# A change to a kernel

A Trainium2 kernel in raw Bass. Each change is traced through the code before it is run; then its result is given, and at the end why.

## The inputs

From the reference program:

~~~python
kernel_name = 'mk_gnn_ffn_d2_gnn_r32_2df3e9'
~~~

The reference program's inputs, by name, type and shape:

~~~text
x: float32 [3125, 256]
src: int32 [53125]
dst: int32 [53125]
edge_weight1: float32 [53125, 1]
L0_gnn_Wq: float32 [256, 256]
L0_gnn_Wk: float32 [256, 256]
L0_gnn_Wv: float32 [256, 256]
L0_gnn_Wp: float32 [256, 256]
L0_gnn_bp: float32 [256]
L0_gnn_ln1_g: float32 [256]
L0_gnn_ln1_b: float32 [256]
L0_gnn_ln2_g: float32 [256]
L0_gnn_ln2_b: float32 [256]
L0_gnn_W1: float32 [256, 1024]
L0_gnn_b1: float32 [1024]
L0_gnn_W2: float32 [1024, 256]
L0_gnn_b2: float32 [256]
L0_ffn_router_w: float32 [8, 256]
L0_ffn_w1: float32 [8, 256, 256]
L0_ffn_b1: float32 [8, 256]
L0_ffn_w2: float32 [8, 256, 256]
L0_ffn_b2: float32 [8, 256]
L1_gnn_W0: float32 [256, 256]
L1_gnn_b0: float32 [256]
L1_gnn_g0: float32 [256]
L1_gnn_beta0: float32 [256]
L1_gnn_W1: float32 [256, 256]
L1_gnn_b1: float32 [256]
L1_gnn_g1: float32 [256]
L1_gnn_beta1: float32 [256]
L1_ffn_Wr: float32 [256, 8]
L1_ffn_br: float32 [8]
L1_ffn_ln_g: float32 [8, 256]
L1_ffn_ln_b: float32 [8, 256]
L1_ffn_W1: float32 [8, 256, 1024]
L1_ffn_b1: float32 [8, 1024]
L1_ffn_W2: float32 [8, 1024, 256]
L1_ffn_b2: float32 [8, 256]
~~~

## The kernel

This version passes the check below. Parts that the changes do not touch are left out, as marked.

~~~python
import math
import numpy as np
import concourse.bass as bass
from concourse import mybir
from contextlib import ExitStack
F32 = mybir.dt.float32
F16 = mybir.dt.float16
F32R = mybir.dt.float32r
I32 = mybir.dt.int32
U16 = mybir.dt.uint16
ALU = mybir.AluOpType
ACT = mybir.ActivationFunctionType
# ... lines 13 to 22 left out
GT = 2
GTURN = 8
# ... lines 25 to 39 left out
GK = -(-(NT * -(-ET // GT) + 2 * GTURN) // P)
# ... lines 41 to 44 left out
KVW = QW + D
# ... lines 46 to 81 left out
F_KBASE = F_GRPW + GK * NT
F_END = F_KBASE + NW
def constants():
    c = np.zeros((P, C_END), np.float32)
    p = np.arange(P)
    c[:, C_IDENT:C_IDENT + P] = np.eye(P)
    c[:, C_IOTA:C_IOTA + P] = p
    c[:, C_TRI:C_TRI + P] = p[:, None] < p[None, :]
    c[:, C_ONES:C_ONES + P] = 1
    c[:, C_WBASE:C_WBASE + NT + 1] = P * np.arange(NT + 1)
    row = p[:, None] + P * np.arange(NT)
    c[:, C_VALID:C_VALID + NT] = row < N
    trash = np.where(row[:, :, None] < N, 0, NSLOT + row[:, :, None] - (NT - 1) * P + P * np.arange(TOPK))
    c[:, C_TRASH:C_TRASH + NT * TOPK] = trash.reshape(P, -1)
    c[:, C_RANK:C_RANK + NT * NEXP] = np.tile(NEXP - np.arange(NEXP), NT)
    c[:, C_WCOL] = p
    c[:, C_COUNT:C_COUNT + NO + 1] = np.arange(NO + 1)
    c[:, C_GROUP:C_GROUP + NGRP] = GN * np.arange(NGRP) + GN - 1
    c[:, C_NEAR:C_NEAR + NGRP] = P - (GN * np.arange(NGRP) + GN - 1)
    c[:, C_UNIT:C_UNIT + UNITS] = UNIT_LO[:UNITS]
    return c
def edge_constants():
    c = np.zeros((P, F_END), np.float32)
    c[:, F_TILE1:F_TILE1 + ETP] = np.arange(ETP) + 1
    c[:, F_TILER:F_TILER + ETP] = ETP - np.arange(ETP)
    c[:, F_GRP:F_GRP + GK] = np.arange(P)[:, None] * GK + np.arange(GK)
    c[:, F_GRPW:F_GRPW + GK * NT] = np.tile(np.arange(NT), GK)
    c[:, F_KBASE:F_KBASE + NW] = P * np.arange(NW)
    return c
class Chain:
    def __init__(self, eng, sem):
        self.eng, self.sem, self.n = eng, sem, 0
    def __call__(self, ins):
        ins.then_inc(self.sem, 1)
        self.n += 1
        self.eng.wait_ge(self.sem, self.n)
def over_tiles(eng, step, count=NT):
    step(0, 0, 0, True, False)
    step(1, 1, 0, True, False)
    with eng.Fori(1, (count - 1) // 2) as i:
        step(2 * i, 0, i, False, False)
        step(2 * i + 1, 1, i, False, False)
    step(count - 1, 0, (count - 1) // 2, False, True)
def over_tiles_by_four(eng, step):
    for b in range(4):
        step(b, b, 0, True, False)
    with eng.Fori(1, NT // 4) as i:
        for b in range(4):
            step(4 * i + b, b, i, False, False)
    step(NT - 1, 0, NT // 4, False, True)
def over_pairs(eng, pairs, step):
    step(0, 0, 0, True, False)
    step(1, 1, 0, True, False)
    with eng.Fori(1, pairs) as i:
        step(2 * i, 0, i, False, False)
        step(2 * i + 1, 1, i, False, False)
def over_odd(eng, pairs, step):
    step(0, 0, 0, True, False)
    step(1, 1, 0, True, False)
    step(2, 0, 1, False, False)
    with eng.Fori(1, pairs) as i:
        step(2 * i + 1, 1, i, False, False)
        step(2 * i + 2, 0, i + 1, False, False)
def wait_if(eng, sem, value):
    if not isinstance(value, int) or value > 0:
        eng.wait_ge(sem, value)
def recycle_semaphores(nc):
    nums = sorted(set(nc.released_uncleared_semaphores))
    runs = []
    for n in nums:
        if runs and runs[-1][1] == n:
            runs[-1][1] = n + 1
        else:
            runs.append([n, n + 1])
    with nc.Block() as block:
        @block.gpsimd
        def _(pool):
            for lo, hi in runs:
                pool.sem_clear(range(lo, hi))
def own_or_first(n):
# ... lines 162 to 168 stand in the diff
    return bass.ds(i, n)
def column(ap, n):
    return ap[:, at(n)]
def finish_ln(k, tag):
    nc, ST = k["nc"], k["ST"]
    with ExitStack() as s:
        tmp = s.enter_context(nc.sbuf_tensor("ln_tmp" + tag, [P, 5, NT + 1], F32))
        msum, diff, m2, sq, std = (tmp[:, j, :] for j in range(5))
        var = k["VAR"][:]
        step = s.enter_context(nc.semaphore("ln_step" + tag))
        var_ready = s.enter_context(nc.semaphore("ln_var_ready" + tag))
        std_ready = s.enter_context(nc.semaphore("ln_std_ready" + tag))
        block = s.enter_context(nc.Block())
        @block.vector
        def _(dve):
            link = Chain(dve, step)
            dve.tensor_tensor(msum, ST[:, :, 1], ST[:, :, 4], ALU.add).then_inc(step, 1)
            dve.tensor_tensor(diff, ST[:, :, 1], ST[:, :, 4], ALU.subtract).then_inc(step, 1)
            link.n = 2
            link(dve.tensor_tensor(m2, ST[:, :, 2], ST[:, :, 5], ALU.add))
            link(dve.tensor_tensor(sq, diff, diff, ALU.mult))
            link(dve.tensor_scalar(m2, m2, 1.0 / D, None, ALU.mult))
            dve.scalar_tensor_tensor(out=var, in0=sq, scalar=0.25, in1=m2, op0=ALU.mult,
                                     op1=ALU.add).then_inc(var_ready, 1)
            dve.wait_ge(std_ready, 1)
            link(dve.reciprocal(k["RSTD"][:], std))
            link(dve.scalar_tensor_tensor(out=k["NMR"][:], in0=msum, scalar=-0.5, in1=k["RSTD"][:],
                                          op0=ALU.mult, op1=ALU.mult))
        @block.scalar
        def _(act):
            act.wait_ge(var_ready, 1)
            act.activation(std, var, ACT.Sqrt, bias=k["EPSC"][:, 0:1]).then_inc(std_ready, 1)
def front(k):
    nc, a, C, ST, X, QX = k["nc"], k["a"], k["C"], k["ST"], k["X"], k["QX"]
    TC = ETP // TCH
    PARTS = ((0, 6), (6, 15), (15, NT))
    HR = 4
    ident, ones = C[:, C_IDENT:C_IDENT + P], C[:, C_ONES:C_ONES + P]
    with ExitStack() as s:
        def sb(name, shape, dt=F32):
            return s.enter_context(nc.sbuf_tensor(name, shape, dt))
        def sem(name):
            return s.enter_context(nc.semaphore(name))
        dsti = sb("dst_int", [P, ETP], I32)
        nfirst, nspan, ncnt = sb("nar_first", [NW, 1]), sb("nar_span", [NW, 1], I32), sb("nar_cnt", [NW, 1])
        nspanf = sb("nar_span_f", [NW, 1])
        nrows = sb("nar_rhs", [NW, 2, NW])
        ntab, ninc, nzero = sb("nar_table", [1, 2, NW]), sb("nar_inc", [1, 2, NW // 2]), sb("nar_zero", [1, NW])
        nfrom, nto = sb("nar_from", [NW, 1]), sb("nar_to", [NW, 1])
        wlo, whi = sb("win_lo", [TC, TCH]), sb("win_hi", [TC, TCH])
        dlo, dhi = sb("diag_lo", [TC, TCH, TC]), sb("diag_hi", [TC, TCH, TC])
        ge, both = sb("win_ge", [NW, ETP]), sb("win_both", [NW, ETP])
        last1, firstr = sb("last_plus1", [NW, 1]), sb("first_rev", [NW, 1])
        span, cnt = sb("win_span", [NT, 1]), sb("win_cnt", [NT, 1])
        spani, cnti = sb("win_span_i", [NT, 1], I32), sb("win_cnt_i", [NT, 1], I32)
        both2 = sb("win_rhs", [NT, 2, NT])
        ws = sb("win_start_cnt", [P, 2, NT])
        zero = sb("win_zero", [P, NT])
        cinc, base = sb("win_cinc", [P, NT]), sb("win_base", [P, NT])
        big = sb("grp_big", [P, GK, NT])
        wv, tv = sb("grp_w", [P, GK]), sb("grp_t", [P, GK])
        table = sb("grp_table", [P, GK], I32)
        pairf, pairi = sb("pair_f", [1, 1]), sb("pair_i", [1, 1], I32)
        w = sb("qkv_w", [P, KD, 3 * D])
        ln = sb("ln_tmp0", [P, 5, NT + 1])
        hs = [sb(f"h_row{b}", [P, D]) for b in range(HR)]
        hT = [sb(f"hT{b}", [P, KD, P]) for b in range(2)]
        kv = [sb(f"kv_out{b}", [P, KVW]) for b in range(HR)]
        sq = [sb(f"qk_square{b}", [P, 2 * D]) for b in range(HR)]
        norm = sb("qk_norm", [P, NT, 2 * HEADS])
        srcf, quarter, dlow = sb("src_f", [P, ETP]), sb("src_quarter", [P, ETP]), sb("dst_window", [P, ETP])
        count, countf, nought, smod, key = k["COUNT"], k["COUNTF"], k["NOUGHT"], k["SMOD"], k["KEY"]
        pD = s.enter_context(nc.psum_tensor("p_dst", [P, 4 * P], F32))
        pLo = s.enter_context(nc.psum_tensor("p_lo", [NW, 4 * P], F32))
        pHi = s.enter_context(nc.psum_tensor("p_hi", [NW, 4 * P], F32))
        pT = s.enter_context(nc.psum_tensor("p_hT", [P, 4, P], F32))
        pQ = [s.enter_context(nc.psum_tensor(f"p_q{b}", [P, 2 * D], F32)) for b in range(2)]
        pKV = [s.enter_context(nc.psum_tensor(f"p_kv{b}", [P, 2 * D], F32)) for b in range(2)]
        pN, pW = pD[:, 0:2 * NW], pD[:, 2 * NW:2 * NW + 2 * NT]
        edge_const_in = sem("edge_const_in")
# ... lines 249 to 313 left out
        def _(dve):
# ... lines 315 to 407 left out
            link(dve.scalar_tensor_tensor(out=span[:], in0=last1[0:NT, :], scalar=float(GT - 1 - ETP),
                                          in1=firstr[0:NT, :], op0=ALU.add, op1=ALU.add))
            link(dve.tensor_scalar(spani[:], span[:], 0.0, None, ALU.max))
            link(dve.tensor_scalar(cnti[:], spani[:], GT.bit_length() - 1, None, ALU.arith_shift_right))
# ... lines 412 to 433 left out
            link(dve.scalar_tensor_tensor(out=base[:], in0=base[:], scalar=-float(GT), in1=ws[:, 0, :],
# ... lines 435 to 451 left out
            link(dve.scalar_tensor_tensor(out=tv[:], in0=grp, scalar=float(GT), in1=tv[:],
# ... lines 453 to 458 left out
            link(dve.tensor_scalar(pairi[:], cinc[0:1, NT - 1:NT], float(GTURN - 1), None, ALU.add))
            link(dve.tensor_scalar(k["GTURNS"][:], pairi[:], GTURN.bit_length() - 1, None, ALU.arith_shift_right))
# ... lines 461 to 586 left out
def adjacency(k):
# ... lines 588 to 590 left out
    with ExitStack() as s:
        def sb(name, shape, dt=F32):
            return s.enter_context(nc.sbuf_tensor("adj_" + name, shape, dt))
        def sem(name):
            return s.enter_context(nc.semaphore("adj_" + name))
# ... lines 596 to 635 left out
        def _(dve):
            link = Chain(dve, step)
            for b in range(2):
                dve.sem_inc(used[b], 1)
# ... lines 640 to 664 left out
            link(dve.tensor_scalar(runs[:, 0:1], k["GTURNS"][:], float(GTURN), -1.0, ALU.mult, ALU.add))
            link(dve.memset(runs[:, 1:2], float(GT - 1)))
# ... lines 667 to 675 left out
        def _(pe):
            def window(w, b, i):
                p = b % 2
                _, m, v0 = chunks_of(pe, ENG.PE, w)
                def add_nothing(first):
                    for c in range(2):
                        mm = pe.matmul(pA[p][:, c, 4 * P - 1:4 * P], nought[:], count[:, 0:1], start=first, stop=not first)
                    return mm
                pe.wait_ge(evicted, w + 1)
                add_nothing(True)
                with pe.Fori(0, m) as j:
                    for n in range(CHUNK):
                        if n == CHUNK - 1:
                            pe.wait_ge(last_made[p], v0 + j + 1)
                        elif n < 2 or n == 3:
                            pe.wait_ge(made[p], (v0 + j) * (CHUNK // 2) + (n + 1) // 2 + 1)
                        for c in range(2):
                            mm = pe.matmul(pA[p][:, c, 0:QS // 2], ohk[p][:, n, :],
                                           ohs[p][:, n, c * (QS // 2):(c + 1) * (QS // 2)], start=False, stop=False)
                    mm.then_inc(used[p], 1)
                add_nothing(False).then_inc(summed, 1)
            over_windows(pe, window)
        @block.scalar
        def _(act):
            act.sem_inc(evicted, 2)
            for b in range(TURN):
                act.sem_inc(stored[b], 16)
            def last_onehot(w, b):
                p = b % 2
                f, m, v0 = chunks_of(act, ENG.Activation, w)
                with act.Fori(0, m) as j:
                    t = nc.s_assert_within(f + CHUNK * j + CHUNK - 1, 0, ETP + CHUNK - 1,
                                           skip_runtime_bounds_check_because=WITHIN)
                    act.wait_ge(used[p], v0 + j + 1)
                    act.activation(far[p][:], countf[:], ACT.Square, scale=-1.0,
                                   bias=column(smod, t)).then_inc(far_ready[p], 1)
                    act.wait_ge(far_ready[p], v0 + j + 1)
                    act.activation(ohs[p][:, CHUNK - 1, :], far[p][:], ACT.Relu, bias=C[:, C_ONES:C_ONES + 1],
                                   scale=-1.0).then_inc(last_made[p], 1)
            def evict(w, b, turn):
                act.wait_ge(stored[b], 16 * turn + 16)
                act.wait_ge(summed, w + 1)
                act.copy(out[b][:].rearrange("p (c s) -> p c s", c=2), pA[b % 2][:, :, 0:QS // 2]).then_inc(evicted, 1)
            act.wait_ge(all_ready, 1)
            act.activation(bound[:, 0:2], mostall[:, 0:2], ACT.Sqrt).then_inc(root_ready, 1)
            last_onehot(0, 0)
            with act.Fori(0, NW // TURN - 1) as i:
                for b in range(TURN):
                    last_onehot(TURN * i + b + 1, (b + 1) % TURN)
                    evict(TURN * i + b, b, i)
            for w in range(NW - TURN, NW):
                if w + 1 < NW:
                    last_onehot(w + 1, (w + 1) % TURN)
                evict(w, w % TURN, w // TURN)
def normalise(eng, k, out, rows, n):
    return eng.tensor_scalar(out, rows, column(k["RSTD"], n), column(k["NMR"], n), ALU.mult, ALU.add)
def heads(ap):
    return ap.rearrange("p (h c) -> p h c", c=HD + 1)
def group_of(nc, engine, table, u):
    packed, = table_values(nc, engine, table, u, [GPACK * (NT + 1) - 1])
    why = "the chip computed the table within these bounds"
    return (nc.s_assert_within(packed & (GPACK - 1), 0, ET, skip_runtime_bounds_check_because=why),
            nc.s_assert_within(packed >> (GPACK.bit_length() - 1), 0, NT, skip_runtime_bounds_check_because=why))
def attention_edges(k):
    nc, a, C, QX, ACC = k["nc"], k["a"], k["C"], k["QX"], k["ACC"]
    ident, where = C[:, C_IDENT:C_IDENT + P], k["WHERE"]
    ENG = mybir.EngineType
    RING = GTURN
    SOON = RING - 1
    with ExitStack() as s:
        def sb(name, shape, dt=F32):
            return s.enter_context(nc.sbuf_tensor(name, shape, dt))
        def sem(name):
            return s.enter_context(nc.semaphore(name))
        kv = [sb(f"kv_pair{r}", [P, GT, KVW]) for r in range(RING)]
        idx = [sb(f"gather_idx{r}", [P, GT], I32) for r in range(RING)]
        spare = k["R"][:].rearrange("p n d -> p (n d)")
        oh = [spare[:, GT * P * r:GT * P * (r + 1)].rearrange("p (j q) -> p j q", q=P) for r in range(RING)]
        dist = [sb(f"dst_distance{q}", [P, GT, P]) for q in range(2)]
        oht = [sb(f"onehot_turned{q}", [P, GT, P]) for q in range(2)]
        prod = sb("qk_prod", [P, GT, QW])
        red = [sb(f"qk_sum{q}", [P, GT, HEADS]) for q in range(2)]
        wv = [spare[:, GT * (P * RING + VWC * v):GT * (P * RING + VWC * (v + 1))].rearrange("p (j c) -> p j c", c=VWC)
              for v in range(4)]
# ... lines 760 to 766 stand in the diff
                                                      sem("wv_ready"))
        sums_ready, acc_done, dist_ready = sem("pair_sums_ready"), sem("acc_done"), sem("dist_ready")
        block = s.enter_context(nc.Block())
        def over_pairs_of_tiles(eng, step):
            turns = eng.value_load(k["GTURNS"][0:1, 0:1], min_val=2, max_val=NG // GTURN - 1)
            for r in range(RING):
                step(r, r, 0, True)
            with eng.Fori(1, turns) as i:
                for r in range(RING):
                    step(RING * i + r, r, i, False)
            return turns
        @block.gpsimd
# ... lines 779 to 788 stand in the diff
            def weigh(u, r):
                dve.wait_ge(exp_ready, u + 1)
                dve.tensor_tensor(wv[r % 4][:, :, 0:D].rearrange("p j (h c) -> p j h c", c=HD),
                                  kv[r][:, :, QW:KVW].rearrange("p j (h c) -> p j h c", c=HD),
                                  wv[r % 4][:, :, D:VW].unsqueeze(3).to_broadcast([P, GT, HEADS, HD]),
                                  ALU.mult).then_inc(wv_ready, 1)
            def fetch(u, r):
                t, _ = group_of(nc, ENG.DVE, k["GROUPS"], u)
                dve.tensor_copy(idx[r][:], k["SRC"][:, at(t, GT)]).then_inc(idx_ready, 1)
            def accumulate(u, q, sums, before):
                _, w = group_of(nc, ENG.DVE, k["GROUPS"], u)
                dve.wait_ge(sums_ready, sums)
                dve.wait_ge(acc_done, before)
                dve.tensor_tensor(ACC[:, at(w), :], ACC[:, at(w), :], pA[q][:, 0:VWC].unsqueeze(1),
# ... lines 803 to 809 stand in the diff
                if not (first and r == 0):
                    weigh(u - 1, (r - 1) % RING)
                fetch(u + SOON, (r + SOON) % RING)
                dve.wait_ge(prod_ready, u + 1)
                wait_if(dve, exp_ready, u - 1)
                dve.tensor_reduce(red[q][:].rearrange("p j h -> p (j h)"),
                                  prod[:].rearrange("p j (h c) -> p (j h) c", c=HD + 1), AX.X,
                                  ALU.add).then_inc(red_ready, 1)
                if not (first and r < 3):
                    accumulate(u - 3, 1 - q, u, u + 1)
            for v in range(4):
                dve.memset(wv[v][:, :, VW:VWC], 1.0)
            dve.sem_inc(acc_done, 4)
            for u in range(SOON):
                fetch(u, u)
            n = over_pairs_of_tiles(dve, step)
            weigh(RING * n - 1, RING - 1)
            accumulate(RING * n - 3, 1, RING * n, RING * n + 1)
            accumulate(RING * n - 2, 0, RING * n + 1, RING * n + 2)
            accumulate(RING * n - 1, 1, RING * n + 2, RING * n + 3)
        @block.scalar
        def _(act):
            def onehots(u, r, q):
                t, w = group_of(nc, ENG.Activation, k["GROUPS"], u)
                wait_if(act, oh_ready, u - 1)
                for j in range(GT):
                    ins = act.activation(dist[q][:, j, :], where[:, at(w), :].squeeze(1), ACT.Square, scale=-1.0,
                                         bias=column(k["DST"], t + j))
                ins.then_inc(dist_ready, 1)
                act.wait_ge(dist_ready, u + 1)
                wait_if(act, sums_ready, u - 5)
                act.activation(oh[r][:], dist[q][:], ACT.Relu, bias=C[:, C_ONES:C_ONES + 1],
                               scale=-1.0).then_inc(oh_ready, 1)
            def copy_turned(u, q):
                act.wait_ge(turned, u + 1)
                wait_if(act, q_ready, u - 1)
                act.copy(oht[q][:], pT[q][:, 0:GT, :]).then_inc(oht_ready, 1)
            def step(u, r, i, first):
                q = r % 2
                t, _ = group_of(nc, ENG.Activation, k["GROUPS"], u)
                copy_turned(u + 2, q)
                act.wait_ge(red_ready, u + 1)
                wait_if(act, sums_ready, u - 1)
                for j in range(GT):
                    ins = act.activation(wv[r % 4][:, j, D:VW], red[q][:, j, :], ACT.Exp, scale=1.0 / math.sqrt(HD),
                                         bias=column(k["BIAS"], t + j))
                ins.then_inc(exp_ready, 1)
                onehots(u + 4, (r + 4) % RING, q)
            act.activation(red[0][:, 0, 0:1], k["EPSC"][:], ACT.Exp)
            onehots(0, 0, 0)
            onehots(1, 1, 1)
            copy_turned(0, 0)
            copy_turned(1, 1)
            onehots(2, 2, 0)
            onehots(3, 3, 1)
            over_pairs_of_tiles(act, step)
        @block.tensor
        def _(pe):
            def turn(u, r, q):
                pe.wait_ge(oh_ready, u + 1)
                wait_if(pe, oht_ready, u - 1)
                for j in range(GT):
                    mm = pe.transpose(pT[q][:, j, :], oh[r][:, j, :], ident)
                mm.then_inc(turned, 1)
            def spread_q(u, q):
                _, w = group_of(nc, ENG.PE, k["GROUPS"], u)
                pe.wait_ge(oht_ready, u + 1)
                wait_if(pe, prod_ready, u - 1)
                for j in range(GT):
                    mm = pe.matmul(pQ[q][:, j, 0:QW], oht[q][:, j, :], QX[:, at(w), :].squeeze(1), start=True,
                                   stop=True)
                mm.then_inc(q_ready, 1)
            def sum_up(u, r, q, weighed):
                pe.wait_ge(wv_ready, weighed)
                pe.wait_ge(acc_done, u + 3)
                for j in range(GT):
                    mm = pe.matmul(pA[q][:, 0:VWC], oh[r][:, j, :], wv[r % 4][:, j, :], start=(j == 0), stop=(j == GT - 1))
                mm.then_inc(sums_ready, 1)
            def step(u, r, i, first):
                q = r % 2
                spread_q(u + 2, q)
                turn(u + 3, (r + 3) % RING, 1 - q)
                if not (first and r < 2):
                    sum_up(u - 2, (r - 2) % RING, q, u - 1)
            pe.sem_inc(sums_ready, 2)
# ... lines 895 to 902 left out
def attention_max(k):
# ... lines 904 to 906 left out
    with ExitStack() as s:
        def sb(name, shape, dt=F32):
            return s.enter_context(nc.sbuf_tensor("amax_" + name, shape, dt))
        def sem(name):
            return s.enter_context(nc.semaphore("amax_" + name))
        idx, kv = sb("idx", [P, 1], I32), sb("kv", [P, KVW])
# ... lines 913 to 919 left out
        idx_ready, tally, kv_in = sem("idx_ready"), sem("tally"), k["amax_kv_in"]
# ... lines 921 to 924 left out
        def over_edge_tiles(eng, step_of):
            groups = eng.value_load(k["MAXRUNS"][0:1, 0:1], min_val=1, max_val=NG)
            tiles = eng.value_load(k["MAXRUNS"][0:1, 1:2], min_val=1, max_val=GT)
            with eng.Fori(0, groups) as g:
                with eng.Fori(0, tiles) as j:
                    step_of(GT * g + j, g, j)
        @block.gpsimd
        def _(pool):
            def tile(v, g, j):
                t, _ = group_of(nc, mybir.EngineType.Pool, k["GROUPS"], g)
                pool.wait_ge(tile_done, v + 1)
                pool.sem_inc(tally, 1)
                pool.tensor_copy(idx[:], k["SRC"][:, at(t + j)]).then_inc(idx_ready, 1)
                pool.wait_ge(idx_ready, v + 1)
                pool.sem_inc(tally, 1)
                pool.indirect_dma_start(kv[:], None, a["kv"], bass.IndirectOffsetOnAxis(
                    ap=idx[:, 0:1], axis=0)).then_inc(kv_in, 16)
            over_edge_tiles(pool, tile)
        @block.vector
        def _(dve):
            STEPS = 7
            def tile(v, g, j):
# ... lines 947 to 952 left out
                dve.sem_inc(oh_ready, 1)
# ... lines 954 to 956 left out
                dve.wait_ge(kv_in, 16 * v + 16)
# ... lines 958 to 969 left out
                dve.sem_inc(tile_done, 1)
            dve.sem_inc(tile_done, 1)
            dve.memset(most[:], -FAR).then_inc(step, 1)
            dve.wait_ge(step, 1)
            dve.sem_inc(step, -1)
# ... lines 975 to 991 left out
def attention_out(k):
    nc, a, C, X, ACC, R, ST = k["nc"], k["a"], k["C"], k["X"], k["ACC"], k["R"], k["ST"]
    ident = C[:, C_IDENT:C_IDENT + P]
    with ExitStack() as s:
        def sb(name, shape, dt=F32):
            return s.enter_context(nc.sbuf_tensor(name, shape, dt))
        def sem(name):
            return s.enter_context(nc.semaphore(name))
# ... lines 1000 to 1015 left out
        def _(dve):
# ... lines 1017 to 1025 left out
            def step(n, b, i, first, last):
# ... lines 1027 to 1032 left out
                if not first or b:
# ... lines 1034 to 1049 left out
        def _(act):
            def step(n, b, i, first, last):
# ... lines 1052 to 1056 left out
        def _(pe):
# ... lines 1058 to 1063 left out
            def step(n, b, i, first, last):
# ... lines 1065 to 1074 left out
def ffn_blocks(k, ln2):
# ... lines 1076 to 1087 left out
    with ExitStack() as s:
        def sb(what, shape, dt=F32):
            return s.enter_context(nc.sbuf_tensor("ffn" + what, shape, dt))
        def sem(what):
            return s.enter_context(nc.semaphore("ffn" + what))
# ... lines 1093 to 1123 left out
        def _(dve):
# ... lines 1125 to 1140 left out
            def step(j, b, i, first, last):
# ... lines 1142 to 1208 left out
        def _(act):
            def step(j, b, i, first, last):
                if not first:
# ... lines 1212 to 1231 left out
        def _(pe):
# ... lines 1233 to 1239 left out
            def step(j, b, i, first, last):
# ... lines 1241 to 1266 left out
        def sem(name):
            return stack.enter_context(nc.semaphore(tag + name))
# ... lines 1269 to 1410 left out
def moe_route(k, layer):
# ... lines 1412 to 1415 left out
    with ExitStack() as s:
        def sb(name, shape, dt=F32):
            return s.enter_context(nc.sbuf_tensor(tag + name, shape, dt))
        def sem(name):
            return s.enter_context(nc.semaphore(tag + name))
# ... lines 1421 to 1423 left out
        m1, m2, rank, wsum = (sb(n, [P, NT]) for n in ("first", "second", "rank", "wsum"))
        member, cum, slot = sb("member", bytok), k["RUN"], sb("slot", byexp)
        before = sb("before", bytok)
# ... lines 1427 to 1533 left out
class Order:
    def __init__(self, k, stack, tag, p_keys, p_rows):
# ... lines 1536 to 1545 left out
        self.first, self.by = sb("first_tile", [1, NB]), sb("needed_by", [1, NGRP, NB])
# ... lines 1547 to 1550 left out
    def vector(self, dve):
# ... lines 1552 to 1592 left out
        link(dve.tensor_copy(self.first[:], self.p_rows[0:1, NB:2 * NB]))
        link(dve.tensor_copy(k["WHEN"][:], self.p_rows[0:1, 2 * NB:3 * NB]))
        link(dve.tensor_tensor(self.by[:], self.first[:].unsqueeze(1).to_broadcast(shape),
# ... lines 1596 to 1630 left out
def experts(k, layer):
# ... lines 1632 to 1640 left out
    RING = 8
    with ExitStack() as s:
        def sb(what, shape, dt=F32):
            return s.enter_context(nc.sbuf_tensor(tag + what, shape, dt))
        def sem(what):
            return s.enter_context(nc.semaphore(tag + what))
# ... lines 1647 to 1671 left out
        tally, residual = sem("tally"), sem("residual")
# ... lines 1673 to 1685 left out
        def _(sp):
            def load_rows(j, b, used):
# ... lines 1688 to 1690 left out
                sp.sem_inc(tally, 1)
                sp.wait_ge(landed, group)
                sp.sem_inc(tally, 1)
# ... lines 1694 to 1697 left out
            def store(j, b, ready):
                slot, _ = block_of(nc, mybir.EngineType.SP, k, j)
                sp.wait_ge(y_ready, ready)
                sp.sem_inc(tally, 1)
                sp.dma_start(slots_out[at(slot)].squeeze(0), y[b][:]).then_inc(y_out[b], 16)
            def light_step(j, b, i, first, last):
                load_rows(j + 1, 1 - b, j)
                _, e = block_of(nc, mybir.EngineType.SP, k, j)
                if not first:
                    sp.wait_ge(y_ready, j - 1)
                    sp.sem_inc(tally, 1)
                load_rest(e, b)
            def step(j, b, i, first, last):
                e = load_rows(j, b, j - 1)
                if first:
                    load_rest(e, b)
                if not first:
                    sp.wait_ge(y_done, j - 1)
                    sp.sem_inc(tally, 1)
                if layer and (not first or j == 1):
                    sp.dma_start(pack[b][:, 0:G], a[name][at(e), :, 0:G].squeeze(0)).then_inc(pack_in[b], 16)
                if not first:
# ... lines 1720 to 1741 left out
            for landed_, count in [(y_out[0], n + 1), (y_out[1], n), (rows_in[0], n + 1), (rows_in[1], n + 1),
                                   (rest_in[0], n + 1), (rest_in[1], n + 1 if layer else n)]:
                sp.wait_ge(landed_, 16 * count)
                sp.sem_inc(tally, 1)
# ... lines 1746 to 1754 left out
        def _(pool):
            for n in range(NT):
                pool.wait_ge(normed_ready, n + 1)
                for j in range(TOPK):
                    pool.indirect_dma_start(a["slots_in"], bass.IndirectOffsetOnAxis(ap=k["SLOT"][:, n, j:j + 1], axis=0),
                                            normed[:, n, :], None).then_inc(scattered[n // GN], 16)
                if n % GN == GN - 1 and n >= GN:
                    pool.wait_ge(scattered[n // GN - 1], 16 * TOPK * GN)
                    pool.sem_inc(landed, 1)
            for g in range(NT // GN - 1, NGRP):
                pool.wait_ge(scattered[g], 16 * TOPK * min(GN, NT - GN * g))
                pool.sem_inc(landed, 1)
            pool.wait_ge(order.ready, 1)
            pool.wait_ge(slots_ready, 2)
            for g in range(NGRP):
                pairs = pool.value_load(k["NEED"][0:1, g:g + 1], min_val=1, max_val=NBLK // 2)
                pool.wait_ge(y_out[0], 16 * (pairs + 1))
                pool.sem_inc(tally, 1)
                pool.wait_ge(y_out[1], 16 * pairs)
                pool.sem_inc(tally, 1)
                for n in range(GN * g, min(GN * g + GN, NT)):
                    for j in range(TOPK):
                        pool.indirect_dma_start(back[:, n, j, :], None, a["slots_out"], bass.IndirectOffsetOnAxis(
                            ap=k["CSLOT"][:, n, j:j + 1], axis=0)).then_inc(back_in[n], 16)
# ... lines 1779 to 1781 left out
        def _(dve):
# ... lines 1783 to 1793 left out
            def step(j, b, i, first, last):
# ... lines 1795 to 1798 left out
                wait_if(dve, y_out[b], 16 * i if not first else 0)
# ... lines 1800 to 1849 left out
        def _(act):
# ... lines 1851 to 1853 left out
            def step(j, b, i, first, last):
                if layer:
                    if not first:
# ... lines 1857 to 1879 left out
        def _(pe):
# ... lines 1881 to 1887 left out
            def step(j, b, i, first, last):
# ... lines 1889 to 1930 left out
def graph_and_experts(k):
# ... lines 1932 to 1945 left out
    RING, SUMS = 4, 8
# ... lines 1947 to 1953 left out
    with ExitStack() as s:
        def sb(name, shape, dt=F32):
            return s.enter_context(nc.sbuf_tensor("ge_" + name, shape, dt))
        def sem(name):
            return s.enter_context(nc.semaphore("ge_" + name))
# ... lines 1959 to 2004 left out
        member, cum, before = ([carve(NEXP, COUNT[ph]) for ph in range(2)] for _ in range(3))
# ... lines 2006 to 2014 left out
        limit, end, begin, last, first, key, past, full, early, pos, shift, word, unit = (carve(1) for _ in range(13))
        unit_of, diag, less, hit = carve(UNITS), carve(P), carve(NB), carve(NO)
        fresh = carve(NO)
        nearest, by, need = carve(NO), carve(NGRP, NO), carve(NGRP)
# ... lines 2019 to 2047 left out
        landed, tally, pack_in, rows_in = sem("landed"), sem("tally"), sems("pack_in", 2), sems("rows_in", 2)
# ... lines 2049 to 2074 left out
        def _(sp):
# ... lines 2076 to 2091 left out
            def load_rows(j, b, used):
# ... lines 2093 to 2095 left out
                sp.sem_inc(tally, 1)
                sp.wait_ge(landed, group)
                sp.sem_inc(tally, 1)
# ... lines 2099 to 2104 left out
            def store(j, b, ready):
                place, _ = block_of(nc, mybir.EngineType.SP, k, j)
                sp.wait_ge(out_ready, ready)
                sp.sem_inc(tally, 1)
                sp.dma_start(slots_out[at(place)].squeeze(0), out[b]).then_inc(y_out[b], 16)
            def step_of(j, b, i):
                e = load_rows(j, b, j - 1)
                sp.wait_ge(e_done, j - 1)
                sp.sem_inc(tally, 1)
# ... lines 2114 to 2134 left out
            for landed_, count in [(y_out[0], n + 1), (y_out[1], n), (rows_in[0], n + 1), (rows_in[1], n + 1),
                                   (rest_in[0], n + 1), (rest_in[1], n + 1)]:
                sp.wait_ge(landed_, 16 * count)
                sp.sem_inc(tally, 1)
# ... lines 2139 to 2261 left out
        def _(pool):
# ... lines 2263 to 2270 left out
            for ph in range(2):
                pool.wait_ge(slots_ready, 2 * ph + 1)
                units = [u for u in range(UNITS) if SPAN[ph][0] <= UNIT_LO[u] < SPAN[ph][1]]
                for u in units:
                    for n in range(UNIT_LO[u], UNIT_LO[u + 1]):
                        pool.wait_ge(normed_ready, n + 1)
                        for j in range(TOPK):
                            pool.indirect_dma_start(a["slots_in"], bass.IndirectOffsetOnAxis(
                                ap=k["SLOT"][:, n, j:j + 1], axis=0), normed[:, n, :], None).then_inc(scattered[u], 16)
                    if u > units[0]:
                        pool.wait_ge(scattered[u - 1], 16 * TOPK * (UNIT_LO[u] - UNIT_LO[u - 1]))
                        pool.sem_inc(landed, 1)
                pool.wait_ge(scattered[units[-1]], 16 * TOPK * (UNIT_LO[units[-1] + 1] - UNIT_LO[units[-1]]))
                pool.sem_inc(landed, 1)
            pool.wait_ge(order_ready, 2)
            pool.wait_ge(slots_ready, 4)
            for g in range(NGRP):
                turns = pool.value_load(k["NEED"][0:1, g:g + 1], min_val=1, max_val=NO // 2 - 1)
                pool.wait_ge(y_out[0], 16 * (turns + 1))
                pool.sem_inc(tally, 1)
                pool.wait_ge(y_out[1], 16 * turns)
                pool.sem_inc(tally, 1)
                for n in range(GN * g, min(GN * g + GN, NT)):
                    for j in range(TOPK):
                        pool.indirect_dma_start(back[j][:, n, :], None, a["slots_out"], bass.IndirectOffsetOnAxis(
                            ap=k["CSLOT"][:, n, j:j + 1], axis=0)).then_inc(back_in[n], 16)
# ... lines 2297 to 2299 left out
        def _(dve):
# ... lines 2301 to 2536 left out
            def late_keys():
# ... lines 2538 to 2557 left out
                tile_of(begin[:, 0:1], first, ohA, cell, ALU.is_le)
                link(dve.tensor_scalar(past, binc[1][:, NEXP - 1:NEXP], pid, None, ALU.is_le))
                link(dve.tensor_scalar(word, early, -1.0, 1.0, ALU.mult, ALU.add))
                link(dve.tensor_tensor(word, word, first, ALU.mult))
# ... lines 2562 to 2569 left out
                link(dve.tensor_scalar(first, first, -1.0, float(P), ALU.mult, ALU.add))
                link(dve.tensor_scalar(past, past, -1.0, 1.0, ALU.mult, ALU.add))
                link(dve.tensor_tensor(first, first, past, ALU.mult))
# ... lines 2573 to 2751 left out
        def _(pe):
# ... lines 2753 to 2836 left out
            def sort_rows(ph):
                n = NO if ph else AHEAD
                third = first[:, 0:1] if ph else ones[:, 0:1]
# ... lines 2840 to 2952 left out
def expert_packs(w1, b1, g, b, w2, b2):
    out = []
    for e in range(len(w1)):
        out.append(np.concatenate([chunks(w1[e]).reshape(P, -1), chunks(w2[e]).reshape(P, -1), cols(b1[e]),
                                   cols(g[e]), cols(b[e]), spread(b2[e])], axis=1))
    return np.stack(out)
def layout(inputs):
# ... lines 2960 to 2965 left out
    return {
# ... lines 2967 to 2970 left out
        "w_qkv": chunks(np.concatenate([i["L0_gnn_Wq"], i["L0_gnn_Wk"], i["L0_gnn_Wv"]], axis=1)),
# ... lines 2972 to 2983 left out
def program(nc, a):
    with ExitStack() as life:
# ... lines 2986 to 2988 left out
        for name in SOFTWARE:
# ... lines 2990 to 3045 left out
~~~

## The check

Each version is built for the chip and then run in the instruction-level simulator with its race detector on. The run must end, and the outputs must be finite and agree with the reference within bounds. A version can fail by a data race, a semaphore race, a deadlock, NaN or inf, wrong values, a read of memory that it has not written, or a refusal by the build. The simulator fills memory that was never written with NaN and refuses most reads of bytes that still belong to an earlier tile. The race detector takes semaphore waits and drains, with what follows from them, as order. Queue order serves between TensorE's matmuls and transposes, except in the row-tile case below; on another engine it does not order a compute instruction's write after an earlier compute instruction's read, whatever the distance. It also counts as data races, when nothing orders them, two engines on one PSUM bank and 32-partition quadrant, reads included; two matmuls from different row tiles of one tiling mode into one bank and quadrant; and two Pool instructions in which different Q7 cores both read or both write the same 16 partitions, the cores being counted from each operand's start partition. A wait on an engine's compute instruction covers its earlier compute instructions. Most reads of SBUF or PSUM bytes last written under another tensor's name are refused, padding included.

## Change 1, to the kernel above

~~~diff
--- before.py
+++ after.py
@@ -162,7 +162,7 @@
     return n if n >= TOGETHER else n - n % GN
 def back_of(n, turn):
     return 16 * TOPK * turn * (1 if n >= TOGETHER else GN)
-SOFTWARE = (["amax_kv_in"] + [f"kv_in{r}" for r in range(GTURN)] +
+SOFTWARE = (["amax_kv_in"] + [f"kv_in{r}_{j}" for r in range(GTURN) for j in range(GT)] +
             [f"scattered{layer}_{g}" for layer, count in ((0, NGRP), (1, UNITS)) for g in range(count)] +
             [f"y_in{n}" for n in range(NT) if n == own_or_first(n)])
 def at(i, n=1):
@@ -760,7 +760,8 @@
         pQ = [s.enter_context(nc.psum_tensor(f"p_edge_q{q}", [P, GT, 4 * P], F32)) for q in range(2)]
         pT = [s.enter_context(nc.psum_tensor(f"p_turned{q}", [P, 4, P], F32)) for q in range(2)]
         pA = [s.enter_context(nc.psum_tensor(f"p_sums{q}", [P, 4 * P], F32)) for q in range(2)]
-        kv_in, idx_ready = [k[f"kv_in{r}"] for r in range(RING)], sem("idx_ready")
+        kv_in = [[k[f"kv_in{r}_{j}"] for j in range(GT)] for r in range(RING)]
+        idx_ready = sem("idx_ready")
         tally = sem("tally")
         oh_ready, turned, oht_ready, q_ready = sem("oh_ready"), sem("oh_turned"), sem("oht_ready"), sem("q_ready")
         prod_ready, red_ready, exp_ready, wv_ready = (sem("prod_ready"), sem("red_ready"), sem("exp_ready"),
@@ -779,10 +780,14 @@
         def _(pool):
             def step(u, r, i, first):
                 pool.wait_ge(idx_ready, u + 1)
-                pool.sem_inc(tally, 1)
                 for j in range(GT):
+                    if r > 0:
+                        pool.wait_ge(kv_in[r - 1][j], 16 * (i + 1))
+                    elif not first:
+                        pool.wait_ge(kv_in[RING - 1][j], 16 * i)
+                    pool.sem_inc(tally, 1)
                     pool.indirect_dma_start(kv[r][:, j, :], None, a["kv"], bass.IndirectOffsetOnAxis(
-                        ap=idx[r][:, j:j + 1], axis=0)).then_inc(kv_in[r], 16)
+                        ap=idx[r][:, j:j + 1], axis=0)).then_inc(kv_in[r][j], 16)
             over_pairs_of_tiles(pool, step)
         @block.vector
         def _(dve):
@@ -803,7 +808,8 @@
                                   ALU.add).then_inc(acc_done, 1)
             def step(u, r, i, first):
                 q = r % 2
-                dve.wait_ge(kv_in[r], 16 * GT * (i + 1))
+                for j in range(GT):
+                    dve.wait_ge(kv_in[r][j], 16 * (i + 1))
                 dve.wait_ge(q_ready, u + 1)
                 wait_if(dve, red_ready, u)
                 dve.tensor_tensor(prod[:], kv[r][:, :, 0:QW], pQ[q][:, :, 0:QW], ALU.mult).then_inc(prod_ready, 1)
~~~

### Trace

1. The hunks in order.
- `SOFTWARE`: `kv_in{r}` becomes `kv_in{r}_{j}`. With GTURN = 8 and GT = 2, 8 semaphore names become 16.
- `attention_edges` set-up: `kv_in` becomes a list of 8 lists of 2. `idx_ready` keeps its `sem("idx_ready")`.
- Pool `step`: a wait on the previous ring slot's semaphore before each gather, `sem_inc(tally, 1)` moved into the j loop, and the completion increment sent to `kv_in[r][j]`.
- DVE `step`: one wait of `16 * GT * (i + 1)` becomes two waits of `16 * (i + 1)`.
- No buffer, PSUM bank, shape or access pattern changes.

2. Names. `k[f"kv_in{r}_{j}"]` is looked up for r in 0..7 and j in 0..1. `SOFTWARE` generates exactly those 16 strings, as RING = GTURN. The program takes `for name in SOFTWARE:` as its source of names; its body is left out. `attention_max` uses `k["amax_kv_in"]`, which stays. No printed line still asks for `kv_in0` or its siblings, so the lookup closes.

3. Semaphore supply. Eight more semaphores are held. The Trainium skill's overview gives 256 per NeuronCore. `attention_edges` itself has 13 of its own: `idx_ready`, `tally`, four around the one-hots, four around the products, three for sums, `acc_done` and `dist_ready`. `recycle_semaphores` clears released ones between phases, but where it is called is left out, as are NT, NGRP, UNITS and TOGETHER. The grouping in `own_or_first` could hint at a tight supply. The total cannot be formed from printed lines. A refusal stays possible but nothing shows it.

4. Pool, first trip (i = 0, first True).
- r = 0, u = 0: wait idx_ready >= 1. For j = 0 and j = 1 neither branch applies, since r > 0 is false and `not first` is false. Each has a tally increment and a gather into `kv[0][:, j, :]`.
- r = 1, u = 1: wait idx_ready >= 2, then kv_in[0][0] >= 16, gather, kv_in[0][1] >= 16, gather. Both targets come from u = 0, already issued.
- r = 7, u = 7: idx_ready >= 8, then kv_in[6][j] >= 16, from u = 6.

5. Pool, loop trip i = 1. r = 0, u = 8: kv_in[7][j] >= 16 * 1 = 16, met by u = 7. r = 1, u = 9: kv_in[0][j] >= 32, namely 16 from u = 0 and 16 from u = 8. Middle trip i = 5: r = 0 waits kv_in[7][j] >= 80, five gathers (turns 0..4), correct. r = 4 waits kv_in[3][j] >= 96, six gathers (turns 0..5), correct. Last trip i = turns - 1: r = 7 waits kv_in[6][j] >= 16 * turns, also issued just before. No value is ever ahead of the issued gathers.

6. Can the added waits close a cycle? A Pool wait at u needs only gather u - 1 with the same j to finish. That gather has been issued and waits for no engine once issued. The gather at u also needs idx_ready >= u + 1. DVE issues seven fetches before its loop, so u = 0..6 have their indices; step 0 does `fetch(7)` after its product instruction, which needs kv of u = 0 and `q_ready` 1. Generally fetch(u + 7) needs kv of u, and Pool reaches u with indices fetched in step u - 7. Q comes from PE and ACT, neither of which waits on Pool. No cycle arises; prefetch runs two gathers at a time instead of more.

7. DVE waits. Step u = 0 waits kv_in[0][0] >= 16 and kv_in[0][1] >= 16, covering both halves of `kv[0]`. At u = 8 both are >= 32. At the last turn both are 16 * turns. The old sum 16 * 2 * (i + 1) is split exactly. `weigh(u - 1, ...)` reads `kv[r - 1]` after the same waits of step u - 1 on the same engine, so both column ranges are covered.

8. Can a different increment meet a wait? Each `kv_in[r][j]` is incremented by one gather per turn. The gather of turn i + 1 (u + 8) needs idx_ready >= u + 9, made by `fetch(u + 8)` in DVE step u + 1. That comes after DVE has passed its waits for step u. So kv_in[r][j] stands at no more than 16 * (i + 1) while DVE waits for it. For the Pool wait in step u, the next increment to `kv_in[r-1][j]` is issued by Pool itself at u + 7, later in its own stream. The skill's DMA page warns that two DMAs in flight on one semaphore can fill each other's count; here each semaphore has one DMA in flight.

9. Buffer reuse. Gather u + 7 overwrites `kv[(u - 1) % 8]`. Its readers are the product of step u - 1 and `weigh(u - 1)` in step u, both ahead of `fetch(u + 7)` on DVE, whose `idx_ready` increment Pool waits for; a wait on that instruction covers the earlier ones. The index slot written by `fetch(u + 7)` was read by the gathers of u - 1, and DVE waited for both halves' full 16 in step u - 1. Had only j = 0 been awaited, column 1 of `kv[r]` would be exposed to the product; the loop over GT closes it.

10. The moved tally. Before, `wait_ge(idx_ready)` was followed by `sem_inc(tally, 1)` and both gathers. Now for r = 0 in the first turn it is wait, inc, gather, inc, gather. For other steps it is wait idx, wait kv, inc, gather, wait kv, inc, gather. An increment stands between the waits and each gather as in the other Pool streams. Its count is larger, GT per step instead of one; no printed line waits on this `tally`, and lines 895 to 902 are left out.

11. Tail. DVE fetches seven entries beyond the last group, but Pool stops at u = 8 * turns - 1, as before. The last gathers are awaited by DVE in its last step on both j. Nothing is left in flight.

12. Weighing. The riskiest new access is the gather into `kv[r][:, 1, :]` under its own semaphore; it is closed for readers by `dve.wait_ge(kv_in[r][j], 16 * (i + 1))` over both j. The added Pool waits only ask for gathers already issued. What remains is the unseen semaphore total, with eight more held. The forecast is a pass with slower gathers.

Verdict before the run: it passes the check (chance of passing: 80 in 100).

### Result

The version passed the check. It also gave the right result on a Trainium2 chip.

## Why change 1 passed

A near version failed with a semaphore race:

~~~text
SemaphoreRace: Pool (I-2552) waits for semaphore $101 kv_in0 >= 16, which can be met by Pool (I-2544) (incremented it to 16) and also by Pool (I-2547) (incremented it to 32): on hardware the wait may pass after either.
~~~

From that version to this one:

~~~diff
--- before.py
+++ after.py
@@ -163,5 +163,5 @@
 def back_of(n, turn):
     return 16 * TOPK * turn * (1 if n >= TOGETHER else GN)
-SOFTWARE = (["amax_kv_in"] + [f"kv_in{r}" for r in range(GTURN)] +
+SOFTWARE = (["amax_kv_in"] + [f"kv_in{r}_{j}" for r in range(GTURN) for j in range(GT)] +
             [f"scattered{layer}_{g}" for layer, count in ((0, NGRP), (1, UNITS)) for g in range(count)] +
             [f"y_in{n}" for n in range(NT) if n == own_or_first(n)])
@@ -761,5 +761,6 @@
         pT = [s.enter_context(nc.psum_tensor(f"p_turned{q}", [P, 4, P], F32)) for q in range(2)]
         pA = [s.enter_context(nc.psum_tensor(f"p_sums{q}", [P, 4 * P], F32)) for q in range(2)]
-        kv_in, idx_ready = [k[f"kv_in{r}"] for r in range(RING)], sem("idx_ready")
+        kv_in = [[k[f"kv_in{r}_{j}"] for j in range(GT)] for r in range(RING)]
+        idx_ready = sem("idx_ready")
         tally = sem("tally")
         oh_ready, turned, oht_ready, q_ready = sem("oh_ready"), sem("oh_turned"), sem("oht_ready"), sem("q_ready")
@@ -780,12 +781,12 @@
             def step(u, r, i, first):
                 pool.wait_ge(idx_ready, u + 1)
-                pool.sem_inc(tally, 1)
                 for j in range(GT):
                     if r > 0:
-                        pool.wait_ge(kv_in[r - 1], 16 * GT * i + 16 * (j + 1))
+                        pool.wait_ge(kv_in[r - 1][j], 16 * (i + 1))
                     elif not first:
-                        pool.wait_ge(kv_in[RING - 1], 16 * GT * i - 16 * (GT - 1 - j))
+                        pool.wait_ge(kv_in[RING - 1][j], 16 * i)
+                    pool.sem_inc(tally, 1)
                     pool.indirect_dma_start(kv[r][:, j, :], None, a["kv"], bass.IndirectOffsetOnAxis(
-                        ap=idx[r][:, j:j + 1], axis=0)).then_inc(kv_in[r], 16)
+                        ap=idx[r][:, j:j + 1], axis=0)).then_inc(kv_in[r][j], 16)
             over_pairs_of_tiles(pool, step)
         @block.vector
@@ -808,5 +809,6 @@
             def step(u, r, i, first):
                 q = r % 2
-                dve.wait_ge(kv_in[r], 16 * GT * (i + 1))
+                for j in range(GT):
+                    dve.wait_ge(kv_in[r][j], 16 * (i + 1))
                 dve.wait_ge(q_ready, u + 1)
                 wait_if(dve, red_ready, u)
~~~

The risky place is Pool's new wait between gathers. In the near version both gathers of a ring slot raised the one semaphore `kv_in[r]`, and the next slot waited with `pool.wait_ge(kv_in[r - 1], 16 * GT * i + 16 * (j + 1))`. For r = 1, i = 0, j = 0 that is `kv_in0` >= 16, the value in the message. Only slot 0's gathers raise `kv_in0`, so I-2544 (to 16) and I-2547 (to 32) are its gathers j = 0 and j = 1 of the first turn. Nothing waits between them, so both can be in flight and either could supply the increments that satisfy the wait.

Here `.then_inc(kv_in[r][j], 16)` gives each column its own semaphore, and `pool.wait_ge(kv_in[r - 1][j], 16 * (i + 1))` names one gather. Before slot r, column j is gathered again, Pool needs a later `idx_ready`. DVE raises it only in the following step, after waiting `kv_in[r][j]` >= `16 * (i + 1)` for both j. So one DMA at most is in flight per semaphore, and its full 16 has one source.

The rule comes from the message, and the Trainium skill's DMA page agrees: two DMAs in flight on one semaphore can fill each other's count. DVE's former wait for `16 * GT * (i + 1)` was sound on a shared semaphore because it asked for the sum of both gathers.

The trace in hindsight. The forecast was right. Step 8 decided it: one gather in flight per semaphore, with the re-issue at u + 8 held behind DVE's `fetch(u + 8)` in step u + 1. Steps 5, 7 and 9 recount correctly.

Step 10 is false in "as in the other Pool streams": in `experts`, `pool.wait_ge(normed_ready, n + 1)` is followed directly by the scatter, with no tally increment between. The increments in this kernel's `attention_edges` stand as that step lists them.

Step 3 left the semaphore total open because lines are left out, and its remark on `own_or_first` was a guess; the result settles that the build accepts 16 gather semaphores. Steps 2 and 10 also leaned on left-out lines. The chip run gave the right result. The near version on a chip: not run.

To carry over. When a wait is added for one of several DMAs that share a semaphore, check whether another in flight can supply the same count: a wait for the full sum is safe, while a partial count needs a semaphore per DMA, or the DMAs it does not count ordered after the wait or after the increments it counts. Then check that each semaphore's next DMA is held behind its waiters or behind the increments they count.
